# Reordered tail of the last batch group: step order, pair-move shares, low-row movers, final output and the closing MLP layers

A Trainium2 kernel in raw Bass, reviewed for correctness before it was run.

## The reference

~~~python
import numpy as np
import jax
import jax.numpy as jnp
def _softmax(x, axis=-1):
    return jax.nn.softmax(x, axis=axis)
def _gelu(x):
    return jax.nn.gelu(x, approximate=True)
def _silu(x):
    return jax.nn.silu(x)
def _sigmoid(x):
    return jax.nn.sigmoid(x)
def _layernorm(x, axis=-1, eps=1e-05):
    m = jnp.mean(x, axis=axis, keepdims=True)
    v = jnp.var(x, axis=axis, keepdims=True)
    return (x - m) / jnp.sqrt(v + eps)
def _scatter_add(tgt, idx, src, axis=0):
    return tgt.at[idx].add(src)
def _segment_sum(src, seg, n):
    return jax.ops.segment_sum(src, seg, n)
kernel_name = 'mk_dlrm_tower_d1_rec_r8_b0b5d6'
def setup_inputs(seed: int=0):
    np.random.seed(seed)
    _w = jnp.asarray
    def _rec_inputs():
        import jax
        import jax.numpy as jnp
        _tk = jax.random.key(seed)
        dense_ctx = jax.random.normal(jax.random.fold_in(_tk, 190), (2048, 16), jnp.float32)
        ids = jnp.stack([jax.random.randint(jax.random.fold_in(_tk, 200 + f), (2048,), 0, v, jnp.int32) for f, v in enumerate([1250, 125000, 12500, 1000, 1250, 1000, 1250, 1250, 1250, 1250, 12500, 1250, 1250, 1250, 12500, 12500, 12500, 1000, 12500, 12500, 1250, 1000, 12500, 1250, 1000, 1250, 1250])], axis=1)
        tbl_0 = 0.05 * jax.random.normal(jax.random.fold_in(_tk, 500 + 0), (1250, 128), jnp.float32)
        tbl_1 = 0.05 * jax.random.normal(jax.random.fold_in(_tk, 500 + 1), (125000, 128), jnp.float32)
        tbl_2 = 0.05 * jax.random.normal(jax.random.fold_in(_tk, 500 + 2), (12500, 128), jnp.float32)
        tbl_3 = 0.05 * jax.random.normal(jax.random.fold_in(_tk, 500 + 3), (1000, 128), jnp.float32)
        tbl_4 = 0.05 * jax.random.normal(jax.random.fold_in(_tk, 500 + 4), (1250, 128), jnp.float32)
        tbl_5 = 0.05 * jax.random.normal(jax.random.fold_in(_tk, 500 + 5), (1000, 128), jnp.float32)
        tbl_6 = 0.05 * jax.random.normal(jax.random.fold_in(_tk, 500 + 6), (1250, 128), jnp.float32)
        tbl_7 = 0.05 * jax.random.normal(jax.random.fold_in(_tk, 500 + 7), (1250, 128), jnp.float32)
        tbl_8 = 0.05 * jax.random.normal(jax.random.fold_in(_tk, 500 + 8), (1250, 128), jnp.float32)
        tbl_9 = 0.05 * jax.random.normal(jax.random.fold_in(_tk, 500 + 9), (1250, 128), jnp.float32)
        tbl_10 = 0.05 * jax.random.normal(jax.random.fold_in(_tk, 500 + 10), (12500, 128), jnp.float32)
        tbl_11 = 0.05 * jax.random.normal(jax.random.fold_in(_tk, 500 + 11), (1250, 128), jnp.float32)
        tbl_12 = 0.05 * jax.random.normal(jax.random.fold_in(_tk, 500 + 12), (1250, 128), jnp.float32)
        tbl_13 = 0.05 * jax.random.normal(jax.random.fold_in(_tk, 500 + 13), (1250, 128), jnp.float32)
        tbl_14 = 0.05 * jax.random.normal(jax.random.fold_in(_tk, 500 + 14), (12500, 128), jnp.float32)
        tbl_15 = 0.05 * jax.random.normal(jax.random.fold_in(_tk, 500 + 15), (12500, 128), jnp.float32)
        tbl_16 = 0.05 * jax.random.normal(jax.random.fold_in(_tk, 500 + 16), (12500, 128), jnp.float32)
        tbl_17 = 0.05 * jax.random.normal(jax.random.fold_in(_tk, 500 + 17), (1000, 128), jnp.float32)
        tbl_18 = 0.05 * jax.random.normal(jax.random.fold_in(_tk, 500 + 18), (12500, 128), jnp.float32)
        tbl_19 = 0.05 * jax.random.normal(jax.random.fold_in(_tk, 500 + 19), (12500, 128), jnp.float32)
        tbl_20 = 0.05 * jax.random.normal(jax.random.fold_in(_tk, 500 + 20), (1250, 128), jnp.float32)
        tbl_21 = 0.05 * jax.random.normal(jax.random.fold_in(_tk, 500 + 21), (1000, 128), jnp.float32)
        tbl_22 = 0.05 * jax.random.normal(jax.random.fold_in(_tk, 500 + 22), (12500, 128), jnp.float32)
        tbl_23 = 0.05 * jax.random.normal(jax.random.fold_in(_tk, 500 + 23), (1250, 128), jnp.float32)
        tbl_24 = 0.05 * jax.random.normal(jax.random.fold_in(_tk, 500 + 24), (1000, 128), jnp.float32)
        tbl_25 = 0.05 * jax.random.normal(jax.random.fold_in(_tk, 500 + 25), (1250, 128), jnp.float32)
        tbl_26 = 0.05 * jax.random.normal(jax.random.fold_in(_tk, 500 + 26), (1250, 128), jnp.float32)
        _rk = jax.random.fold_in(_tk, 7)
        W_top1 = 0.0521996 * jax.random.normal(jax.random.fold_in(_tk, 801), (367, 512), jnp.float32)
        W_top2 = 0.0441942 * jax.random.normal(jax.random.fold_in(_tk, 802), (512, 256), jnp.float32)
        W_top3 = 0.0625 * jax.random.normal(jax.random.fold_in(_tk, 803), (256, 1), jnp.float32)
        b_top1 = jnp.zeros((512,), jnp.float32)
        b_top2 = jnp.zeros((256,), jnp.float32)
        return (dense_ctx, ids, tbl_0, tbl_1, tbl_2, tbl_3, tbl_4, tbl_5, tbl_6, tbl_7, tbl_8, tbl_9, tbl_10, tbl_11, tbl_12, tbl_13, tbl_14, tbl_15, tbl_16, tbl_17, tbl_18, tbl_19, tbl_20, tbl_21, tbl_22, tbl_23, tbl_24, tbl_25, tbl_26, W_top1, b_top1, W_top2, b_top2, W_top3)
    dense_ctx, ids, tbl_0, tbl_1, tbl_2, tbl_3, tbl_4, tbl_5, tbl_6, tbl_7, tbl_8, tbl_9, tbl_10, tbl_11, tbl_12, tbl_13, tbl_14, tbl_15, tbl_16, tbl_17, tbl_18, tbl_19, tbl_20, tbl_21, tbl_22, tbl_23, tbl_24, tbl_25, tbl_26, W_top1, b_top1, W_top2, b_top2, W_top3 = _rec_inputs()
    def _L0_rec_setup():
        import jax, jax.numpy as jnp
        import numpy as np
        B, F, D = (2048, 27, 128)
        _TRIL_I, _TRIL_J = np.tril_indices(F, k=-1)
        key = jax.random.key(seed)
        features = jax.random.normal(key, (B, F, D), dtype=jnp.float32)
        return {'features': features}
    _L0_rec_all = _L0_rec_setup()
    _L0_rec_in = {k: v for k, v in _L0_rec_all.items() if k in ()}
    del _L0_rec_all
    return {'dense_ctx': dense_ctx, 'ids': ids, 'tbl_0': tbl_0, 'tbl_1': tbl_1, 'tbl_2': tbl_2, 'tbl_3': tbl_3, 'tbl_4': tbl_4, 'tbl_5': tbl_5, 'tbl_6': tbl_6, 'tbl_7': tbl_7, 'tbl_8': tbl_8, 'tbl_9': tbl_9, 'tbl_10': tbl_10, 'tbl_11': tbl_11, 'tbl_12': tbl_12, 'tbl_13': tbl_13, 'tbl_14': tbl_14, 'tbl_15': tbl_15, 'tbl_16': tbl_16, 'tbl_17': tbl_17, 'tbl_18': tbl_18, 'tbl_19': tbl_19, 'tbl_20': tbl_20, 'tbl_21': tbl_21, 'tbl_22': tbl_22, 'tbl_23': tbl_23, 'tbl_24': tbl_24, 'tbl_25': tbl_25, 'tbl_26': tbl_26, 'W_top1': W_top1, 'b_top1': b_top1, 'W_top2': W_top2, 'b_top2': b_top2, 'W_top3': W_top3}
def reference(dense_ctx, ids, tbl_0, tbl_1, tbl_2, tbl_3, tbl_4, tbl_5, tbl_6, tbl_7, tbl_8, tbl_9, tbl_10, tbl_11, tbl_12, tbl_13, tbl_14, tbl_15, tbl_16, tbl_17, tbl_18, tbl_19, tbl_20, tbl_21, tbl_22, tbl_23, tbl_24, tbl_25, tbl_26, W_top1, b_top1, W_top2, b_top2, W_top3):
    import jax
    import jax.numpy as jnp
    def _L0_rec_ref(features):
        import jax, jax.numpy as jnp
        import numpy as np
        B, F, D = (2048, 27, 128)
        _TRIL_I, _TRIL_J = np.tril_indices(F, k=-1)
        xactions = jnp.einsum('bfd,bgd->bfg', features, features)
        activations = xactions[:, _TRIL_I, _TRIL_J]
        return activations
    e = jnp.stack([tbl_0[ids[:, 0]], tbl_1[ids[:, 1]], tbl_2[ids[:, 2]], tbl_3[ids[:, 3]], tbl_4[ids[:, 4]], tbl_5[ids[:, 5]], tbl_6[ids[:, 6]], tbl_7[ids[:, 7]], tbl_8[ids[:, 8]], tbl_9[ids[:, 9]], tbl_10[ids[:, 10]], tbl_11[ids[:, 11]], tbl_12[ids[:, 12]], tbl_13[ids[:, 13]], tbl_14[ids[:, 14]], tbl_15[ids[:, 15]], tbl_16[ids[:, 16]], tbl_17[ids[:, 17]], tbl_18[ids[:, 18]], tbl_19[ids[:, 19]], tbl_20[ids[:, 20]], tbl_21[ids[:, 21]], tbl_22[ids[:, 22]], tbl_23[ids[:, 23]], tbl_24[ids[:, 24]], tbl_25[ids[:, 25]], tbl_26[ids[:, 26]]], axis=1)
    z = _L0_rec_ref(e)
    z = z.reshape(z.shape[0], -1)
    h = jnp.concatenate([z, dense_ctx], axis=1)
    h = jnp.maximum(h @ W_top1 + b_top1, 0.0)
    h = jnp.maximum(h @ W_top2 + b_top2, 0.0)
    y = h @ W_top3
    return y
_drawn_inputs = setup_inputs
def setup_inputs(seed=0):
    import zlib
    import numpy as np
    out = dict(_drawn_inputs(seed))
    spreads = {'b_top1': (0.0, 0.1), 'b_top2': (0.0, 0.1)}
    factors = {}
    for name, (base, spread) in spreads.items():
        noise = np.random.default_rng([zlib.crc32(name.encode()), seed]).standard_normal(out[name].shape)
        drawn = base * np.exp(spread * noise) if base else spread * noise
        out[name] = jnp.asarray(drawn.astype(out[name].dtype))
    for name, factor in factors.items():
        out[name] = (out[name] * factor).astype(out[name].dtype)
    return out
~~~

## The kernel before

This version passed the check below.

~~~python
from contextlib import ExitStack
import numpy as np
import concourse.bass as bass
from concourse import mybir
F32 = mybir.dt.float32
F32R = mybir.dt.float32r
I32 = mybir.dt.int32
U32 = mybir.dt.uint32
ALU = mybir.AluOpType
ACT = mybir.ActivationFunctionType
P = 128
BATCH = 2048
FEATURES = 27
DIM = 128
DENSE = 16
VOCAB = [1250, 125000, 12500, 1000, 1250, 1000, 1250, 1250, 1250, 1250, 12500, 1250, 1250, 1250,
         12500, 12500, 12500, 1000, 12500, 12500, 1250, 1000, 12500, 1250, 1000, 1250, 1250]
HIDDEN1, HIDDEN2 = 512, 256
N_HOT = [10] * 8
MOST_HOT, LEAST_HOT = max(N_HOT), min(N_HOT)
HOT = sorted(range(FEATURES), key=lambda f: (VOCAB[f], f))[:MOST_HOT]
COLD = [f for f in range(FEATURES) if f not in HOT] + HOT[LEAST_HOT:]
ORDER = COLD + HOT[:LEAST_HOT]
MOST_COLD = FEATURES - LEAST_HOT
CHUNKS_OF = [-(-VOCAB[f] // P) for f in HOT]
CHUNK_AT = [sum(CHUNKS_OF[:k]) for k in range(MOST_HOT)]
ALL_CHUNKS = sum(CHUNKS_OF)
MAX_CHUNKS = max(CHUNKS_OF)
WIDTHS = sorted(set(CHUNKS_OF))
TILES = BATCH // P
GROUP_TILES = 2
COLS = GROUP_TILES * P
GROUPS = TILES // GROUP_TILES
LAST = GROUPS - 1
STRIPS = 4
STRIP = P // STRIPS
PAIR_COLS = FEATURES - 1
BANK_ROWS = 16
PAIR_BANKS = COLS // (STRIPS * BANK_ROWS)
TILE_BANKS = PAIR_BANKS // GROUP_TILES
FILL_RING = 4
IDS_RING = 6
ONE_HOT_RING = 20
RAW_SLOTS = 4
def hot_fills(g):
    return [(k, min(2, N_HOT[g] - k)) for k in range(0, N_HOT[g], 2)]
def cold_fills(g):
    n = FEATURES - N_HOT[g]
    return [(c, min(4, n - c)) for c in range(0, n, 4)]
def order():
    steps = []
    for g in range(GROUPS):
        hot = [("hot", g, j) for j in range(len(hot_fills(g)))]
        cold = [[("cold", g, t, j) for j in range(len(cold_fills(g)))] for t in range(GROUP_TILES)]
        if g == 0:
            steps += hot[:3] + cold[0] + hot[3:] + [("pairs", g, 0)] + cold[1][:2] + [("pairs", g, 1)] + cold[1][2:]
        else:
            b = g - 1
            steps += [hot[0]] + ([("layer3", b - 1)] if b > 0 else [])
            steps += [("pairs", b, 2), hot[1], ("pairs", b, 3), hot[2]] + cold[0][:2] + [hot[3]] + cold[0][2:4]
            steps += hot[4:] + cold[0][4:] + [("layer1", b), ("pairs", g, 0)] + cold[1][:2]
            steps += [("layer2", b, 0), ("pairs", g, 1)] + cold[1][2:]
            if g < LAST:
                steps.append(("layer2", b, 1))
    return steps + [("pairs", LAST, 2), ("layer2", LAST - 1, 1), ("pairs", LAST, 3), ("layer3", LAST - 1)]
STEPS = order()
def numbered(*kinds):
    return {step: n for n, step in enumerate(s for s in STEPS if s[0] in kinds)}
FILL = numbered("hot", "cold")
HOT_FILL = numbered("hot")
COLD_FILL = numbered("cold")
BANK = numbered("pairs")
NEXT_HOT = {a: b for a, b in zip(list(HOT_FILL), list(HOT_FILL)[1:])}
def strips_of(engine, g, bank):
    alone = {("dve", 1): range(STRIPS), ("act", 1): range(0)} if g == LAST else {
        ("act", 2): range(STRIPS), ("dve", 2): range(0)}
    shared = range(2) if engine == "dve" else range(2, STRIPS)
    return tuple(alone.get((engine, bank), shared))
def moved_through(engine, number):
    return sum(1 for _, g, bank in list(BANK)[:max(number, 0)] if strips_of(engine, g, bank))
def halves(k):
    n = CHUNKS_OF[k]
    return (0, n // 2), (n // 2, n)
def one_hot_parts():
    found, chunk = {}, 0
    for step in HOT_FILL:
        k0, n = hot_fills(step[1])[step[2]]
        for k in range(k0, k0 + n):
            for half, (c0, c1) in enumerate(halves(k)):
                found[step, k, half] = len(found), chunk
                chunk += c1 - c0
    return found
PARTS = one_hot_parts()
PART_ENDS = [first + halves(k)[half][1] - halves(k)[half][0] for (_, k, half), (_, first) in PARTS.items()]
def runs_of(step):
    k0, n = hot_fills(step[1])[step[2]]
    widths = CHUNKS_OF[k0:k0 + n]
    return [(w, widths.index(w), widths.index(w) + widths.count(w)) for w in sorted(set(widths))]
def localised_through(n):
    return sum(len(runs_of(step)) for step in list(HOT_FILL)[:n + 1])
def parts_through(step):
    return max(number for (s, _, _), (number, _) in PARTS.items() if s == step) + 1
def parts_in_the_way(end):
    return sum(1 for last in ([0] + PART_ENDS)[:-1] if last < end - ONE_HOT_RING)
PAIRS = FEATURES * (FEATURES - 1) // 2
CHUNKS = -(-(PAIRS + DENSE) // P)
HIGH = FEATURES - STRIPS * CHUNKS
LOW_SLOTS = -(-(HIGH - 1) // STRIPS)
SLOTS = LOW_SLOTS + CHUNKS
K2 = HIDDEN1 // P
M2 = HIDDEN2 // P
Z_MOVES = HIGH
def place(i):
    strip = (i - 1) % STRIPS
    return strip, SLOTS - len(range(strip, PAIR_COLS, STRIPS)) + (i - 1) // STRIPS
def homes():
    filled = {i: i for i in range(HIGH, FEATURES)}
    found = {}
    def put(name, n, high):
        strip, slot = place(high)
        found[name] = strip, slot - LOW_SLOTS, filled[high]
        filled[high] += n
    put(0, DENSE, STRIP - DENSE)
    for low in reversed(range(1, HIGH)):
        put(low, low, min(filled, key=lambda i: (filled[i], i)))
    assert all(PAIR_COLS <= n <= STRIP for n in filled.values())
    return found
HOMES = homes()
ALL_LOWS = list(range(1, HIGH)) + [0]
def lows_by(engine, t):
    return ALL_LOWS[("sp", "pool").index(engine)::2]
def contraction_rows():
    def pair(i, j):
        hi, lo = max(ORDER[i], ORDER[j]), min(ORDER[i], ORDER[j])
        return hi * (hi - 1) // 2 + lo
    rows = [None] * (CHUNKS * P)
    for i in range(1, FEATURES):
        if i < HIGH:
            strip, chunk, first = HOMES[i]
        else:
            strip, chunk, first = place(i)[0], place(i)[1] - LOW_SLOTS, 0
        at = chunk * P + STRIP * strip + first
        rows[at:at + i] = [pair(i, j) for j in range(i)]
    strip, chunk, first = HOMES[0]
    at = chunk * P + STRIP * strip + first
    rows[at:at + DENSE] = range(PAIRS, PAIRS + DENSE)
    return rows
def wait_count(engine, semaphore, count):
    if count > 0:
        engine.wait_ge(semaphore, count)
def build(nc, ids, ids_hot, tables, dense, w1, w2, vectors_dram, out):
    with ExitStack() as ctx:
        def sb(name, shape, dtype=F32):
            return ctx.enter_context(nc.sbuf_tensor(name, shape, dtype))
        def sem(name):
            return ctx.enter_context(nc.semaphore(name))
        ids_sb = sb("ids_sb", [P, TILES * FEATURES], I32)
        rows = sb("rows", [P, GROUP_TILES, MOST_COLD, DIM])
        hot_ids = sb("hot_ids", [P, IDS_RING, 2 * COLS], I32)
        table_hi = sb("table_hi", [P, ALL_CHUNKS, DIM], F32R)
        table_lo = sb("table_lo", [P, ALL_CHUNKS, DIM], F32R)
        one_hot = sb("one_hot", [P, ONE_HOT_RING, COLS], F32R)
        first_row_int = sb("first_row_int", [P, len(WIDTHS)], I32)
        first_row = sb("first_row", [P, len(WIDTHS)])
        ident = sb("ident", [P, P])
        et = sb("et", [P, COLS, FEATURES])
        w1_sb = sb("w1_sb", [P, CHUNKS, HIDDEN1])
        w2_sb = sb("w2_sb", [P, K2, HIDDEN2])
        vectors = sb("vectors", [P, K2 + 2 * M2])
        b1_sb, b2_sb, w3_sb = vectors[:, 0:K2], vectors[:, K2:K2 + M2], vectors[:, K2 + M2:K2 + 2 * M2]
        y_row = sb("y_row", [1, COLS])
        work = sb("work", [P, max(SLOTS + K2 + M2, (RAW_SLOTS - 1) * MAX_CHUNKS * DIM // COLS), COLS])
        pair_cols = work[:, 0:SLOTS, :]
        low_cols, zt = work[:, 0:LOW_SLOTS, :], work[:, LOW_SLOTS:SLOTS, :]
        h1, h2 = work[:, SLOTS:SLOTS + K2, :], work[:, SLOTS + K2:SLOTS + K2 + M2, :]
        work_flat = work[:, :, :].rearrange("p a b -> p (a b)")
        raw = [work_flat[:, s * MAX_CHUNKS * DIM:(s + 1) * MAX_CHUNKS * DIM] for s in range(RAW_SLOTS - 1)]
        raw.append(w1_sb[:, :, :].rearrange("p a b -> p (a b)"))
        fill_ps = [ctx.enter_context(nc.psum_tensor(f"fill_ps{i}", [P, 512], F32)) for i in range(FILL_RING)]
        pair_ps = [ctx.enter_context(nc.psum_tensor(f"pair_ps{i}", [P, 512], F32)) for i in range(2)]
        mlp_ps = [ctx.enter_context(nc.psum_tensor(f"mlp_ps{i}", [P, 512], F32)) for i in range(2)]
        y_ps = [mlp_ps[0][STRIP * t:STRIP * t + 1, COLS:COLS + P] for t in range(GROUP_TILES)]
        y_last_ps = [pair_ps[t][0:1, 0:P] for t in range(GROUP_TILES)]
        first_ids_in = sem("first_ids_in")
        ids_in = sem("ids_in")
        rows_in = [[sem(f"rows_in{t}_{j}") for j in range(-(-MOST_COLD // 4))] for t in range(GROUP_TILES)]
        hot_ids_in = [sem(f"hot_ids_in{s}") for s in range(IDS_RING)]
        raw_in = [sem(f"raw_in{s}") for s in range(RAW_SLOTS)]
        hi_made = sem("hi_made")
        lo_made = sem("lo_made")
        hot_made = sem("hot_made")
        hot_used = sem("hot_used")
        consts = sem("consts")
        ident_ok = sem("ident_ok")
        first_row_ok = sem("first_row_ok")
        hot_ids_local = sem("hot_ids_local")
        cold_full = sem("cold_full")
        fill_moved = sem("fill_moved")
        pair_full = sem("pair_full")
        pair_moved_v = sem("pair_moved_v")
        pair_moved_a = sem("pair_moved_a")
        zt_clear = sem("zt_clear")
        z_in = sem("z_in")
        z_last_in = [sem(f"z_last_in{t}") for t in range(GROUP_TILES)]
        z_last_by_pool = [sem(f"z_last_by_pool{t}") for t in range(GROUP_TILES)]
        w_in = sem("w_in")
        h1_full = sem("h1_full")
        h1_done = sem("h1_done")
        h2_full = sem("h2_full")
        h2_done = sem("h2_done")
        y_full = sem("y_full")
        y_done = sem("y_done")
        stored = sem("stored")
        N_W = CHUNKS + 3
        block = ctx.enter_context(nc.Block())
        def wait_moved(engine, number):
            wait_count(engine, pair_moved_v, moved_through("dve", number))
            wait_count(engine, pair_moved_a, moved_through("act", number))
        def complete_zt(engine, g, c0, c1, lows, landed):
            wait_moved(engine, BANK["pairs", g, c1 // (COLS // PAIR_BANKS) - 1] + 1)
            for low in lows:
                strip, chunk, first = HOMES[low]
                row = STRIP * strip + first
                if low == 0:
                    engine.dma_start(zt[row:row + DENSE, chunk, c0:c1],
                                     dense[:, g * COLS + c0:g * COLS + c1]).then_inc(landed, 16)
                else:
                    from_row, slot = STRIP * place(low)[0], place(low)[1]
                    engine.dma_start(zt[row:row + low, chunk, c0:c1],
                                     low_cols[from_row:from_row + low, slot, c0:c1]).then_inc(landed, 16)
        def gathered(g, t, j):
            return 16 * sum(cold_fills(i)[j][1] for i in range(g + 1) if j < len(cold_fills(i)))
        def mlp_psum(m):
            return mlp_ps[m // 2][:, (m % 2) * COLS:(m % 2 + 1) * COLS]
        def raw_table(k):
            return raw[k % RAW_SLOTS][:, 0:CHUNKS_OF[k] * DIM].rearrange("p (c d) -> p c d", d=DIM)
        def load_hot_ids(engine, step):
            _, g, j = step
            k0, n = hot_fills(g)[j]
            slot = HOT_FILL[step] % IDS_RING
            engine.dma_start(hot_ids[:, slot, 0:n * COLS],
                             ids_hot[g, k0 * COLS:(k0 + n) * COLS].partition_broadcast(P)
                             ).then_inc(hot_ids_in[slot], 16)
        def move_pairs(engine, g, bank, strips, moved, copy):
            if not strips:
                return
            engine.wait_ge(pair_full, BANK["pairs", g, bank] + 1)
            for s in strips:
                frm = pair_ps[bank % 2][STRIP * s:STRIP * s + PAIR_COLS, 0:BANK_ROWS * PAIR_COLS].rearrange(
                    "p (r g) -> p g r", r=BANK_ROWS)
                at = bank // TILE_BANKS * P + s * STRIP + bank % TILE_BANKS * BANK_ROWS
                for q in range(STRIPS):
                    last = copy(pair_cols[STRIP * q:STRIP * q + PAIR_COLS, place(q + 1)[1]:, at:at + BANK_ROWS],
                                frm[:, q::STRIPS, :])
            last.then_inc(moved, 1)
        @block.sync
        def _(sp):
            def load_table(k):
                wait_count(sp, lo_made, k - RAW_SLOTS + 1)
                sp.dma_start(raw[k % RAW_SLOTS][:, 0:CHUNKS_OF[k] * DIM],
                             tables[HOT[k]].rearrange("(p c) d -> p (c d)", p=P)).then_inc(raw_in[k % RAW_SLOTS], 16)
            sp.dma_start(ids_sb[:, 0:FEATURES], ids[:, 0:FEATURES]).then_inc(first_ids_in, 16)
            for k in range(3):
                load_table(k)
            sp.dma_start(ids_sb[:, FEATURES:], ids[:, FEATURES:]).then_inc(ids_in, 16)
            for k in range(3, MOST_HOT):
                load_table(k)
            def store(g):
                sp.wait_ge(y_done, g + (GROUP_TILES if g == LAST else 1))
                sp.dma_start(out[0:1, g * COLS:(g + 1) * COLS], y_row[0:1, :]).then_inc(stored, 16)
            fills = list(HOT_FILL)
            for step in STEPS:
                if step[0] == "hot" and HOT_FILL[step] + IDS_RING < len(fills):
                    sp.wait_ge(hot_made, parts_through(step))
                    load_hot_ids(sp, fills[HOT_FILL[step] + IDS_RING])
                elif step[0] == "pairs" and step[2] == PAIR_BANKS - 1 and step[1] < LAST:
                    complete_zt(sp, step[1], 0, COLS, ALL_LOWS, z_in)
                elif step == ("pairs", LAST, 1):
                    complete_zt(sp, LAST, 0, P, lows_by("sp", 0), z_last_in[0])
                elif step == ("pairs", LAST, PAIR_BANKS - 1):
                    complete_zt(sp, LAST, P, COLS, lows_by("sp", 1), z_last_in[1])
                if step[0] == "pairs" and step[1] > 0 and step[2] == PAIR_BANKS - 1:
                    store(step[1] - 1)
            store(LAST)
            sp.wait_ge(stored, 16 * GROUPS)
        @block.gpsimd
        def _(pool):
            for n, width in enumerate(WIDTHS):
                nc.gpsimd.iota(first_row_int[:, n:n + 1], pattern=[[0, 1]], base=0,
                               channel_multiplier=width).then_inc(consts, 1)
            nc.gpsimd.memset(ident[:, :], 0.0).then_inc(ident_ok, 1)
            pool.wait_ge(ident_ok, 1)
            nc.gpsimd.affine_select(out=ident[:, :], in_=ident[:, :], compare_op=ALU.not_equal, fill=1.0, base=0,
                                    pattern=[[-1, P]], channel_multiplier=1).then_inc(ident_ok, 1)
            pool.wait_ge(first_ids_in, 16)
            for g in range(GROUPS):
                for t in range(GROUP_TILES):
                    tile = g * GROUP_TILES + t
                    if tile == 1:
                        pool.wait_ge(ids_in, 16)
                    for j, (c0, n) in enumerate(cold_fills(g)):
                        if g > 0:
                            freed = ("cold", g - 1, t, min(j, len(cold_fills(g - 1)) - 1))
                            pool.wait_ge(cold_full, COLD_FILL[freed] + 1)
                        for c in range(c0, c0 + n):
                            f = COLD[c]
                            nc.gpsimd.indirect_dma_start(
                                out=rows[:, t, c, :], out_offset=None, in_=tables[f],
                                in_offset=bass.IndirectOffsetOnAxis(
                                    ap=ids_sb[:, tile * FEATURES + f:tile * FEATURES + f + 1].bitcast(U32), axis=0),
                            ).then_inc(rows_in[t][j], 16)
            complete_zt(pool, LAST, 0, P, lows_by("pool", 0), z_last_by_pool[0])
            complete_zt(pool, LAST, P, COLS, lows_by("pool", 1), z_last_by_pool[1])
        @block.tensor
        def _(pe):
            def fill_bank(step):
                n = FILL[step]
                wait_count(pe, fill_moved, n + 1 - FILL_RING)
                return fill_ps[n % FILL_RING]
            def transposes(step):
                _, g, t, j = step
                c0, n = cold_fills(g)[j]
                pe.wait_ge(rows_in[t][j], gathered(g, t, j))
                bank = fill_bank(step)
                for c in range(n):
                    last = nc.tensor.transpose(bank[:, c * P:(c + 1) * P], rows[:, t, c0 + c, :], ident[:, :])
                last.then_inc(cold_full, 1)
            def look_up(step):
                _, g, j = step
                k0, n = hot_fills(g)[j]
                bank = fill_bank(step)
                for k in range(k0, k0 + n):
                    if all(N_HOT[i] <= k for i in range(g)):
                        pe.wait_ge(hi_made, k + 1)
                        pe.wait_ge(lo_made, k + 1)
                    to = bank[:, (k - k0) * COLS:(k - k0 + 1) * COLS]
                    for half, (c0, c1) in enumerate(halves(k)):
                        part, first = PARTS[step, k, half]
                        pe.wait_ge(hot_made, part + 1)
                        for c in range(c0, c1):
                            hot = one_hot[:, (first + c - c0) % ONE_HOT_RING, :]
                            nc.tensor.matmul(to, table_hi[:, CHUNK_AT[k] + c, :], hot, start=(c == 0), stop=False)
                            last = nc.tensor.matmul(to, table_lo[:, CHUNK_AT[k] + c, :], hot,
                                                    start=False, stop=(c == CHUNKS_OF[k] - 1))
                        last.then_inc(hot_used, 1)
            def row_pairs(step):
                _, g, bank = step
                t = bank // TILE_BANKS
                if bank % TILE_BANKS == 0:
                    pe.wait_ge(fill_moved, 1 + max(FILL["cold", g, t, len(cold_fills(g)) - 1],
                                                   FILL["hot", g, len(hot_fills(g)) - 1]))
                wait_moved(pe, BANK[step] - 1)
                for r in range(BANK_ROWS):
                    for s in range(STRIPS):
                        row = t * P + s * STRIP + bank % TILE_BANKS * BANK_ROWS + r
                        last = nc.tensor.matmul(
                            pair_ps[bank % 2][32 * s:32 * s + PAIR_COLS, r * PAIR_COLS:(r + 1) * PAIR_COLS],
                            et[:, row, 0:FEATURES - 1], et[:, row, 1:FEATURES], start=True, stop=True)
                last.then_inc(pair_full, 1)
            def layer1(g):
                if g == 0:
                    pe.wait_ge(w_in, 16 * N_W)
                pe.wait_ge(z_in, (g + 1) * (16 * Z_MOVES))
                wait_count(pe, y_done, g)
                for m in range(K2):
                    for c in range(CHUNKS):
                        last = nc.tensor.matmul(mlp_psum(m), w1_sb[:, c, m * P:(m + 1) * P], zt[:, c, :],
                                                start=(c == 0), stop=(c == CHUNKS - 1))
                    if m % 2 == 1:
                        last.then_inc(h1_full, 1)
            def layer1_last(t):
                pe.wait_ge(z_last_in[t], 16 * (Z_MOVES - len(lows_by("pool", t))))
                pe.wait_ge(z_last_by_pool[t], 16 * len(lows_by("pool", t)))
                for m in range(K2):
                    for c in range(CHUNKS):
                        last = nc.tensor.matmul(fill_ps[m][:, t * P:(t + 1) * P], w1_sb[:, c, m * P:(m + 1) * P],
                                                zt[:, c, t * P:(t + 1) * P], start=(c == 0), stop=(c == CHUNKS - 1))
                    last.then_inc(h1_full, 1)
            def layer2(g, m):
                for c in range(K2):
                    if m == 0:
                        pe.wait_ge(h1_done, g * K2 + max(c, 1) + 1)
                    last = nc.tensor.matmul(mlp_ps[m][:, 0:COLS], w2_sb[:, c, m * P:(m + 1) * P], h1[:, c, :],
                                            start=(c == 0), stop=(c == K2 - 1))
                last.then_inc(h2_full, 1)
            def layer2_last(t):
                for m in range(M2):
                    for c in range(K2):
                        if m == 0:
                            pe.wait_ge(h1_done, (LAST + t) * K2 + c + 1)
                        last = nc.tensor.matmul(mlp_ps[m][:, t * P:(t + 1) * P], w2_sb[:, c, m * P:(m + 1) * P],
                                                h1[:, c, t * P:(t + 1) * P], start=(c == 0), stop=(c == K2 - 1))
                    last.then_inc(h2_full, 1)
            def layer3(g):
                for c in range(M2):
                    pe.wait_ge(h2_done, g * M2 + c + 1)
                    for t in range(GROUP_TILES):
                        last = nc.tensor.matmul(y_ps[t], w3_sb[:, c:c + 1], h2[:, c, t * P:(t + 1) * P],
                                                start=(c == 0), stop=(c == M2 - 1))
                last.then_inc(y_full, 1)
            def layer3_last(t):
                wait_moved(pe, len(BANK))
                for c in range(M2):
                    pe.wait_ge(h2_done, (LAST + t) * M2 + c + 1)
                    last = nc.tensor.matmul(y_last_ps[t], w3_sb[:, c:c + 1], h2[:, c, t * P:(t + 1) * P],
                                            start=(c == 0), stop=(c == M2 - 1))
                last.then_inc(y_full, 1)
            pe.wait_ge(ident_ok, 2)
            for step in STEPS:
                if step[0] == "hot":
                    look_up(step)
                elif step[0] == "cold":
                    transposes(step)
                elif step[0] == "pairs":
                    row_pairs(step)
                elif step[0] == "layer1":
                    layer1(step[1])
                elif step[0] == "layer2":
                    layer2(step[1], step[2])
                else:
                    layer3(step[1])
            pe.wait_ge(fill_moved, len(FILL))
            layer1_last(0)
            pe.wait_ge(y_done, LAST)
            layer2_last(0)
            layer1_last(1)
            layer3_last(0)
            layer2_last(1)
            layer3_last(1)
        @block.scalar
        def _(act):
            for step in list(HOT_FILL)[:IDS_RING]:
                load_hot_ids(act, step)
            def load_weights(step):
                if step[0] == "cold" and step[1:3] == (0, 1) and step[3] < CHUNKS:
                    c = step[3]
                    act.wait_ge(lo_made, MOST_HOT)
                    act.dma_start(w1_sb[:, c, :], w1[c * P:(c + 1) * P, :]).then_inc(w_in, 16)
                elif step in (("hot", 1, 2), ("hot", 1, 3)):
                    c = K2 // 2 * (step[2] - 2)
                    act.dma_start(w2_sb[:, c:c + K2 // 2, :], w2[c * P:(c + K2 // 2) * P, :].rearrange(
                        "(c p) n -> p c n", p=P)).then_inc(w_in, 16)
                    if c == 0:
                        act.dma_start(vectors[:, :], vectors_dram).then_inc(w_in, 16)
            def make_high(k):
                act.wait_ge(raw_in[k % RAW_SLOTS], 16 * (k // RAW_SLOTS + 1))
                nc.scalar.copy(table_hi[:, CHUNK_AT[k]:CHUNK_AT[k] + CHUNKS_OF[k], :],
                               raw_table(k)).then_inc(hi_made, 1)
            def move_cold(step):
                _, g, t, j = step
                c0, n = cold_fills(g)[j]
                act.wait_ge(cold_full, COLD_FILL[step] + 1)
                nc.scalar.copy(et[:, t * P:(t + 1) * P, c0:c0 + n].rearrange("p r f -> p f r"),
                               fill_ps[FILL[step] % FILL_RING][:, 0:n * P].rearrange("p (f r) -> p f r", f=n)
                               ).then_inc(fill_moved, 1)
            def move_hot(step):
                _, g, j = step
                k0, n = hot_fills(g)[j]
                slot = ORDER.index(HOT[k0])
                if j == 0:
                    wait_count(act, pair_full, g * PAIR_BANKS)
                act.wait_ge(hot_used, parts_through(step))
                nc.scalar.copy(et[:, :, slot:slot + n].rearrange("p r f -> p f r"),
                               fill_ps[FILL[step] % FILL_RING][:, 0:n * COLS].rearrange("p (f r) -> p f r", f=n)
                               ).then_inc(fill_moved, 1)
            def relu1(g, m):
                act.wait_ge(h1_full, g * (K2 // 2) + m // 2 + 1)
                nc.scalar.activation(h1[:, m, :], mlp_psum(m), ACT.Relu, bias=b1_sb[:, m:m + 1]).then_inc(h1_done, 1)
            def relu1_last(t, m):
                act.wait_ge(h1_full, LAST * (K2 // 2) + t * K2 + m + 1)
                nc.scalar.activation(h1[:, m, t * P:(t + 1) * P], fill_ps[m][:, t * P:(t + 1) * P], ACT.Relu,
                                     bias=b1_sb[:, m:m + 1]).then_inc(h1_done, 1)
            def relu2(g, m):
                act.wait_ge(h2_full, g * M2 + m + 1)
                nc.scalar.activation(h2[:, m, :], mlp_ps[m][:, 0:COLS], ACT.Relu,
                                     bias=b2_sb[:, m:m + 1]).then_inc(h2_done, 1)
            def relu2_last(t, m):
                act.wait_ge(h2_full, (LAST + t) * M2 + m + 1)
                nc.scalar.activation(h2[:, m, t * P:(t + 1) * P], mlp_ps[m][:, t * P:(t + 1) * P], ACT.Relu,
                                     bias=b2_sb[:, m:m + 1]).then_inc(h2_done, 1)
            def pairs(step):
                _, g, bank = step
                if bank == 0:
                    if g == 0:
                        act.wait_ge(zt_clear, 1)
                    wait_count(act, z_in, g * (16 * Z_MOVES))
                move_pairs(act, g, bank, strips_of("act", g, bank), pair_moved_a, nc.scalar.copy)
            def output(g):
                act.wait_ge(y_full, g + 1)
                wait_count(act, stored, 16 * g)
                nc.scalar.copy(y_row[0:1, 0:P], y_ps[0])
                nc.scalar.copy(y_row[0:1, P:COLS], y_ps[1]).then_inc(y_done, 1)
            early = []
            for k in range(4):
                make_high(k)
            for step in STEPS:
                if step[0] == "hot":
                    if step[1] == 0:
                        for k in range(2 * step[2] + 4, min(2 * step[2] + 6, MOST_HOT)):
                            make_high(k)
                    if step[1] > 0 and step[2] < 2:
                        early.append(step)
                        continue
                    move_hot(step)
                    load_weights(step)
                elif step[0] == "cold":
                    move_cold(step)
                    load_weights(step)
                elif step[0] == "pairs":
                    pairs(step)
                    if step[2] == PAIR_BANKS - 1:
                        for filled in early:
                            move_hot(filled)
                        early = []
                        if step[1] > 0:
                            output(step[1] - 1)
                elif step[0] == "layer1":
                    if step[1] == 0:
                        act.wait_ge(w_in, 16 * N_W)
                    for m in range(K2):
                        relu1(step[1], m)
                elif step[0] == "layer2":
                    relu2(step[1], step[2])
            for m in range(K2):
                relu1_last(0, m)
            for m in range(M2):
                relu2_last(0, m)
            for m in range(K2):
                relu1_last(1, m)
            for m in range(M2):
                relu2_last(1, m)
        @block.vector
        def _(dve):
            dve.wait_ge(consts, len(WIDTHS))
            nc.vector.tensor_copy(first_row[:, :], first_row_int[:, :]).then_inc(first_row_ok, 1)
            dve.wait_ge(first_row_ok, 1)
            def make_low(k):
                c0, c1 = CHUNK_AT[k], CHUNK_AT[k] + CHUNKS_OF[k]
                dve.wait_ge(raw_in[k % RAW_SLOTS], 16 * (k // RAW_SLOTS + 1))
                dve.wait_ge(hi_made, k + 1)
                nc.vector.tensor_tensor(table_lo[:, c0:c1, :], raw_table(k), table_hi[:, c0:c1, :].bitcast(F32),
                                        ALU.subtract).then_inc(lo_made, 1)
            def localise_ids(step):
                slot = HOT_FILL[step] % IDS_RING
                dve.wait_ge(hot_ids_in[slot], 16 * (HOT_FILL[step] // IDS_RING + 1))
                for width, k0, k1 in runs_of(step):
                    ids = hot_ids[:, slot, k0 * COLS:k1 * COLS]
                    n = WIDTHS.index(width)
                    nc.vector.tensor_scalar(ids.bitcast(F32), ids, first_row[:, n:n + 1], None, ALU.subtract
                                            ).then_inc(hot_ids_local, 1)
            def make_one_hots(step, k):
                slot = HOT_FILL[step] % IDS_RING
                k0 = hot_fills(step[1])[step[2]][0]
                ids = hot_ids[:, slot, (k - k0) * COLS:(k - k0 + 1) * COLS].bitcast(F32)
                dve.wait_ge(hot_ids_local, localised_through(HOT_FILL[step]))
                for half, (c0, c1) in enumerate(halves(k)):
                    part, first = PARTS[step, k, half]
                    wait_count(dve, hot_used, parts_in_the_way(first + c1 - c0))
                    wait_count(dve, hot_made, part)
                    for c in range(c0, c1):
                        last = nc.vector.tensor_scalar(one_hot[:, (first + c - c0) % ONE_HOT_RING, :], ids,
                                                       float(c), None, ALU.is_equal)
                    last.then_inc(hot_made, 1)
            def output_last(t):
                dve.wait_ge(y_full, LAST + t + 1)
                nc.vector.tensor_copy(y_row[0:1, t * P:(t + 1) * P], y_last_ps[t]).then_inc(y_done, 1)
            def tables_of(step):
                k0, n = hot_fills(step[1])[step[2]]
                return range(k0, k0 + n)
            localise_ids(("hot", 0, 0))
            for step in HOT_FILL:
                if step[1] == 0:
                    for k in tables_of(step):
                        make_low(k)
                        make_one_hots(step, k)
                        if k == tables_of(step)[0]:
                            localise_ids(NEXT_HOT[step])
            dve.wait_ge(lo_made, MOST_HOT)
            nc.vector.memset(zt, 0.0).then_inc(zt_clear, 1)
            dve.wait_ge(zt_clear, 1)
            for step in STEPS:
                if step[0] == "hot" and NEXT_HOT.get(step, ("hot", 0, 0))[1] > 0:
                    following = NEXT_HOT[step]
                    for k in tables_of(following):
                        make_one_hots(following, k)
                        if k == tables_of(following)[0] and following in NEXT_HOT:
                            localise_ids(NEXT_HOT[following])
                elif step[0] == "pairs":
                    _, g, bank = step
                    if bank == 0:
                        wait_count(dve, z_in, g * (16 * Z_MOVES))
                    move_pairs(dve, g, bank, strips_of("dve", g, bank), pair_moved_v, nc.vector.tensor_copy)
            dve.wait_ge(stored, 16 * LAST)
            for t in range(GROUP_TILES):
                output_last(t)
def kernel(**inputs):
    import concourse.bacc as bacc
    from concourse.bass_utils import run_bass_kernel_spmd
    nc = bacc.Bacc("TRN2", target_bir_lowering=False, num_devices=1)
    arrays = {}
    def dram(name, array):
        array = np.ascontiguousarray(array)
        arrays[name] = array
        return nc.dram_tensor(name, array.shape, mybir.dt.from_np(array.dtype), kind="ExternalInput").ap()
    def by_tile(columns):
        n = columns.shape[1]
        return columns.reshape(P, TILES, n).transpose(2, 1, 0).reshape(n, BATCH)
    ids_np = np.asarray(inputs["ids"])
    hot_np = by_tile(ids_np[:, HOT]).reshape(MOST_HOT, GROUPS, COLS).transpose(1, 0, 2).reshape(GROUPS, MOST_HOT * COLS)
    ids = dram("ids_d", ids_np.reshape(P, TILES * FEATURES))
    ids_hot = dram("ids_hot_d", hot_np)
    tables = []
    for f in range(FEATURES):
        rows = np.asarray(inputs[f"tbl_{f}"])
        if f in HOT:
            rows = np.concatenate([rows, np.zeros((-len(rows) % P, DIM), rows.dtype)])
        tables.append(dram(f"tbl_{f}_d", rows))
    dense = dram("dense_d", by_tile(np.asarray(inputs["dense_ctx"])))
    w1_np = np.zeros((CHUNKS * P, HIDDEN1), np.float32)
    for row, source in enumerate(contraction_rows()):
        if source is not None:
            w1_np[row] = inputs["W_top1"][source]
    w1 = dram("w1_d", w1_np)
    w2 = dram("w2_d", inputs["W_top2"])
    vectors = dram("vectors_d", np.concatenate(
        [np.asarray(inputs[name]).reshape(-1, P).T for name in ("b_top1", "b_top2", "W_top3")], axis=1))
    out = nc.dram_tensor("out_d", (1, BATCH), F32, kind="ExternalOutput").ap()
    build(nc, ids, ids_hot, tables, dense, w1, w2, vectors, out)
    result = run_bass_kernel_spmd(nc, [arrays], core_ids=[0])
    return np.ascontiguousarray(result.results[0]["out_d"].reshape(TILES, P).T).reshape(BATCH, 1)
~~~

## The change

The change shortens the end of the kernel. In the last group all pair banks run before the previous group's second layer. The moves out of PSUM are re-divided between VectorE and ScalarE, and the second tile's low-row DMAs are spread over the pool, act and sp queues. After the loop, first-layer work for both tiles is issued ahead of second-layer work, so TensorE does not idle while ScalarE applies each relu. VectorE takes over the output copy of group `LAST - 1`.

~~~diff
--- before.py
+++ after.py
@@ -57,13 +57,14 @@
         else:
             b = g - 1
             steps += [hot[0]] + ([("layer3", b - 1)] if b > 0 else [])
             steps += [("pairs", b, 2), hot[1], ("pairs", b, 3), hot[2]] + cold[0][:2] + [hot[3]] + cold[0][2:4]
-            steps += hot[4:] + cold[0][4:] + [("layer1", b), ("pairs", g, 0)] + cold[1][:2]
-            steps += [("layer2", b, 0), ("pairs", g, 1)] + cold[1][2:]
+            steps += hot[4:] + cold[0][4:] + [("layer1", b), ("pairs", g, 0)]
             if g < LAST:
-                steps.append(("layer2", b, 1))
-    return steps + [("pairs", LAST, 2), ("layer2", LAST - 1, 1), ("pairs", LAST, 3), ("layer3", LAST - 1)]
+                steps += cold[1][:2] + [("layer2", b, 0), ("pairs", g, 1)] + cold[1][2:] + [("layer2", b, 1)]
+            else:
+                steps += cold[1][:-1] + [("pairs", g, 1), cold[1][-1], ("pairs", g, 2), ("pairs", g, 3)]
+    return steps + [("layer2", LAST - 1, 0), ("layer2", LAST - 1, 1)]
 STEPS = order()
 def numbered(*kinds):
     return {step: n for n, step in enumerate(s for s in STEPS if s[0] in kinds)}
 FILL = numbered("hot", "cold")
@@ -71,12 +72,14 @@
 COLD_FILL = numbered("cold")
 BANK = numbered("pairs")
 NEXT_HOT = {a: b for a, b in zip(list(HOT_FILL), list(HOT_FILL)[1:])}
 def strips_of(engine, g, bank):
-    alone = {("dve", 1): range(STRIPS), ("act", 1): range(0)} if g == LAST else {
-        ("act", 2): range(STRIPS), ("dve", 2): range(0)}
-    shared = range(2) if engine == "dve" else range(2, STRIPS)
-    return tuple(alone.get((engine, bank), shared))
+    if g == LAST:
+        shares = {"dve": (STRIPS, STRIPS, 0, STRIPS - 1), "act": (0, 0, STRIPS, 1)}
+    else:
+        shares = {"dve": (2, 2, 0, 2), "act": (2, 2, STRIPS, 2)}
+    n = shares[engine][bank]
+    return tuple(range(n) if engine == "dve" else range(STRIPS - n, STRIPS))
 def moved_through(engine, number):
     return sum(1 for _, g, bank in list(BANK)[:max(number, 0)] if strips_of(engine, g, bank))
 def halves(k):
     n = CHUNKS_OF[k]
@@ -127,9 +130,10 @@
     return found
 HOMES = homes()
 ALL_LOWS = list(range(1, HIGH)) + [0]
 def lows_by(engine, t):
-    return ALL_LOWS[("sp", "pool").index(engine)::2]
+    movers = (("sp", "pool"), ("pool", "act", "sp", "pool", "act"))[t]
+    return [low for n, low in enumerate(ALL_LOWS) if movers[n % len(movers)] == engine]
 def contraction_rows():
     def pair(i, j):
         hi, lo = max(ORDER[i], ORDER[j]), min(ORDER[i], ORDER[j])
         return hi * (hi - 1) // 2 + lo
@@ -420,13 +424,14 @@
                 else:
                     layer3(step[1])
             pe.wait_ge(fill_moved, len(FILL))
             layer1_last(0)
+            layer3(LAST - 1)
+            layer1_last(1)
             pe.wait_ge(y_done, LAST)
             layer2_last(0)
-            layer1_last(1)
+            layer2_last(1)
             layer3_last(0)
-            layer2_last(1)
             layer3_last(1)
         @block.scalar
         def _(act):
             for step in list(HOT_FILL)[:IDS_RING]:
@@ -511,25 +516,25 @@
                     if step[2] == PAIR_BANKS - 1:
                         for filled in early:
                             move_hot(filled)
                         early = []
-                        if step[1] > 0:
+                        if 0 < step[1] < LAST:
                             output(step[1] - 1)
+                        elif step[1] == LAST:
+                            complete_zt(act, LAST, P, COLS, lows_by("act", 1), z_last_in[1])
                 elif step[0] == "layer1":
                     if step[1] == 0:
                         act.wait_ge(w_in, 16 * N_W)
                     for m in range(K2):
                         relu1(step[1], m)
                 elif step[0] == "layer2":
                     relu2(step[1], step[2])
-            for m in range(K2):
-                relu1_last(0, m)
-            for m in range(M2):
-                relu2_last(0, m)
-            for m in range(K2):
-                relu1_last(1, m)
-            for m in range(M2):
-                relu2_last(1, m)
+            for t in range(GROUP_TILES):
+                for m in range(K2):
+                    relu1_last(t, m)
+            for t in range(GROUP_TILES):
+                for m in range(M2):
+                    relu2_last(t, m)
         @block.vector
         def _(dve):
             dve.wait_ge(consts, len(WIDTHS))
             nc.vector.tensor_copy(first_row[:, :], first_row_int[:, :]).then_inc(first_row_ok, 1)
@@ -589,8 +594,12 @@
                     _, g, bank = step
                     if bank == 0:
                         wait_count(dve, z_in, g * (16 * Z_MOVES))
                     move_pairs(dve, g, bank, strips_of("dve", g, bank), pair_moved_v, nc.vector.tensor_copy)
+            dve.wait_ge(y_full, LAST)
+            dve.wait_ge(stored, 16 * (LAST - 1))
+            nc.vector.tensor_copy(y_row[0:1, 0:P], y_ps[0])
+            nc.vector.tensor_copy(y_row[0:1, P:COLS], y_ps[1]).then_inc(y_done, 1)
             dve.wait_ge(stored, 16 * LAST)
             for t in range(GROUP_TILES):
                 output_last(t)
 def kernel(**inputs):
~~~

## The check

The check is the build for the chip, then a run in the instruction-level simulator with its race detector on. The run must end, and the outputs must be finite and agree with the reference within bounds. The ways it can end:

A. it passes
B. a data race: two accesses to the same memory (SBUF, PSUM or DRAM) that nothing orders, a PSUM bank conflict among them
C. a semaphore race: a wait that different increments can meet, or an increment or clear that is not ordered with a wait and can change what the wait sees
D. deadlock or hang: instructions wait on each other for ever, whether the build finds the cycle, the simulator stops, or the run times out
E. NaN or inf turns up in an output or on the way
F. wrong values: finite, but they differ from the reference by more than the check allows
G. a read of memory that was never written or still holds another tile's data, or an access out of bounds
H. the build refuses the kernel: no space, an operand or instruction that the hardware rules do not allow, or a check of the builder such as low-precision accumulation
I. the chip stops the program with an error

## The review, before the run

Sizes: GROUPS 8, LAST 7, K2 4, M2 2, 15 low moves, 5 hot fills and 5 cold fills per tile.

**Step order.** Group 7 now ends `cold(7,1,0..3), pairs 1, cold(7,1,4), pairs 2, pairs 3, layer2(6,0), layer2(6,1)`. `pairs(7,2)` waits for `fill_moved` of `cold(7,1,4)`. ScalarE reaches that move unblocked, because it has no strips in banks 0 and 1. No cycle found.

**Shares.** Bank 3 gives dve strips 0–2 and act strip 3. Banks 0 and 1 are dve only, and bank 2 is act only. Each bank is covered once, the shared bank is split by quadrant, and `moved_through` derives its counts from the same function.

**Low rows.** Tile 0 has sp 8 and pool 7. Tile 1 has pool 6, act 6 and sp 3. `layer1_last(1)` waits for 16·9 on `z_last_in[1]`, which is all of sp plus act, and 16·6 on the pool semaphore. Two queues increment `z_last_in[1]`, but its only wait needs the full total. Each mover first waits for both engines' moves of bank (7,3).

**y path.** Act does outputs 0–5 and dve does output 6 after `y_full >= 7` and `stored >= 96`. That orders the seventh `y_done` after the sixth and protects `y_row`. `layer2_last(0)` overwrites `mlp_ps[0]` only after `y_done >= 7`. `store(6)` and `store(7)` still match.

**h1 and h2 in SBUF.** `relu1_last(0)` writes h1 after `layer1_last(0)`, which follows `layer2(6,1)` on PE. `relu2_last(0)` writes h2 after `layer2_last(0)`, which follows `layer3(6)`. The counts 29..36 on `h1_done` and 15..18 on `h2_done` agree with the new ScalarE order.

**PSUM banks in the tail: least trusted.** `layer1_last(t)` writes `fill_ps[m][:, t*P:(t+1)*P]`, so both tiles share the four fill banks on all 128 partitions. `relu1_last(0, m)` reads columns 0–127 of bank m, and `layer1_last(1)` writes columns 128–255 of it.

In the old order `layer2_last(0)` stood between them. Its `pe.wait_ge(h1_done, (LAST + t) * K2 + c + 1)` reached 32, so every tile-0 relu had finished reading. The new order is `layer1_last(0)`, `layer3(LAST - 1)`, `layer1_last(1)`.

The `layer3` call waits only for `h2_done >= 14`. That is `relu2(6,1)`, which ScalarE runs before `relu1_last(0, 0)`. The z semaphores say nothing about it either, since act issues its DMAs still earlier. Nothing orders the tile-0 relu reads with PE's tile-1 writes of the same banks.

The second layer repeats the pattern. `layer2_last(1)` writes `mlp_ps[m][:, P:2P]` while `relu2_last(0, m)` may still read columns 0–127. PE's strongest wait there is `h1_done >= 36`, signalled by `relu1_last(1, 3)`, which ScalarE now runs before `relu2_last(0, 0)`. The old order had `layer3_last(0)` between, waiting for `h2_done` 15 and 16.

Disjoint columns do not help: the Trainium skill's "PSUM — Partial Sum Buffer" page puts collisions at bank × quadrant, whatever the addresses. The rest of the kernel respects that. `layer1` signals only after both halves of a bank (`if m % 2 == 1`), `layer2` waits with `max(c, 1)` before reusing bank 0, and `y_last_ps` uses two separate banks.

By likely timing the relus finish before PE returns to their banks, so values would probably be right. A detector that works from semaphore ordering should still report the pair. One that compares only bytes or simulated times might not.

**Numerics and operands.** Operand shapes and dtypes keep forms already used. VectorE copying PSUM partition 32 to `y_row` partition 0 is legal. The start flag on the second half of a bank clears bits, not data, and nothing accumulates across the halves.

Chances: A 24, B 66, C 4, D 2, E 0.5, F 1.5, G 1, H 0.5, I 0.5.

Forecast: B.

## The result

The version failed with a data race.

~~~text
PsumBankConflict: PSUM bank conflict (core 0): PE WRITE(fill_ps0) and the earlier Activation READ(fill_ps0) both use PSUM bank 0, partitions 0-31, and nothing orders them: the earlier instruction is Activation instruction #503 and engine PE is only synchronized with Activation instructions through #502. Two engines may not access one 2048-byte PSUM bank within the same 32-partition quadrant at the same time, reads included and whether or not their bytes overlap (here partitions 0-127 on Activation and 0-127 on PE): the bank is one single-ported RAM per partition and the hardware does not arbitrate. On trn2 the NEFF runs to completion and NRT reports TRAINIUM_NC_ERROR_TYPE_PSUM_COLLISION (NRT_EXEC_COMPLETED_WITH_ERR, code 1004), a colliding read can return corrupted data and a colliding Activation or DVE write is mostly dropped; measured for every pairing of a PE write, an Activation read or write and a DVE read or write in one block, clean across quadrants and across banks. Order the two with a semaphore wait, or put them on different banks. (neuron-cc's scheduler fences such pairs, in a pass concourse does not run; Tile serializes the accesses to each PSUM bank.)
Prior Instruction I-6447 : ACT Activation wait:S[h1_full]>=15 out=[dt.float32@work_set+1792:[[3840, 128], [1, 128]]] in=[dt.float32@fill_ps0_set:[[512, 128], [1, 128]], dt.float32@vectors_set:[[8, 128], [1, 1]], 1, 0] func=ActivationFunctionType.Relu  update:S[h1_done]++1
Current Instruction I-5659 :  PE Matmult wait:S[z_last_by_pool1]>=96 out=[dt.float32@fill_ps0_set+128:[[512, 128], [1, 128]]] in=[dt.float32@work_set+1152:[[3840, 128], [1, 128]], dt.float32@w1_sb_set:[[1536, 128], [1, 128]]] start_tensor_calc=True stop_tensor_calc=False tile_size=(128, 128) tile_position=(0, 0) 
~~~

## The repair

A later version passed the same check. Against the failing version:

~~~diff
--- before.py
+++ after.py
@@ -236,6 +236,10 @@
             return 16 * sum(cold_fills(i)[j][1] for i in range(g + 1) if j < len(cold_fills(i)))
         def mlp_psum(m):
             return mlp_ps[m // 2][:, (m % 2) * COLS:(m % 2 + 1) * COLS]
+        def h1_last_psum(t, m):
+            return fill_ps[2 * t + m // 2][:, (m % 2) * P:(m % 2 + 1) * P]
+        def h2_last_psum(t, m):
+            return (mlp_ps, fill_ps)[t][m][:, 0:P]
         def raw_table(k):
             return raw[k % RAW_SLOTS][:, 0:CHUNKS_OF[k] * DIM].rearrange("p (c d) -> p c d", d=DIM)
         def load_hot_ids(engine, step):
@@ -377,9 +381,10 @@
                 pe.wait_ge(z_last_by_pool[t], 16 * len(lows_by("pool", t)))
                 for m in range(K2):
                     for c in range(CHUNKS):
-                        last = nc.tensor.matmul(fill_ps[m][:, t * P:(t + 1) * P], w1_sb[:, c, m * P:(m + 1) * P],
+                        last = nc.tensor.matmul(h1_last_psum(t, m), w1_sb[:, c, m * P:(m + 1) * P],
                                                 zt[:, c, t * P:(t + 1) * P], start=(c == 0), stop=(c == CHUNKS - 1))
-                    last.then_inc(h1_full, 1)
+                    if m % 2 == 1:
+                        last.then_inc(h1_full, 1)
             def layer2(g, m):
                 for c in range(K2):
                     if m == 0:
@@ -392,7 +397,7 @@
                     for c in range(K2):
                         if m == 0:
                             pe.wait_ge(h1_done, (LAST + t) * K2 + c + 1)
-                        last = nc.tensor.matmul(mlp_ps[m][:, t * P:(t + 1) * P], w2_sb[:, c, m * P:(m + 1) * P],
+                        last = nc.tensor.matmul(h2_last_psum(t, m), w2_sb[:, c, m * P:(m + 1) * P],
                                                 h1[:, c, t * P:(t + 1) * P], start=(c == 0), stop=(c == K2 - 1))
                     last.then_inc(h2_full, 1)
             def layer3(g):
@@ -472,8 +477,8 @@
                 act.wait_ge(h1_full, g * (K2 // 2) + m // 2 + 1)
                 nc.scalar.activation(h1[:, m, :], mlp_psum(m), ACT.Relu, bias=b1_sb[:, m:m + 1]).then_inc(h1_done, 1)
             def relu1_last(t, m):
-                act.wait_ge(h1_full, LAST * (K2 // 2) + t * K2 + m + 1)
-                nc.scalar.activation(h1[:, m, t * P:(t + 1) * P], fill_ps[m][:, t * P:(t + 1) * P], ACT.Relu,
+                act.wait_ge(h1_full, (LAST + t) * (K2 // 2) + m // 2 + 1)
+                nc.scalar.activation(h1[:, m, t * P:(t + 1) * P], h1_last_psum(t, m), ACT.Relu,
                                      bias=b1_sb[:, m:m + 1]).then_inc(h1_done, 1)
             def relu2(g, m):
                 act.wait_ge(h2_full, g * M2 + m + 1)
@@ -481,7 +486,7 @@
                                      bias=b2_sb[:, m:m + 1]).then_inc(h2_done, 1)
             def relu2_last(t, m):
                 act.wait_ge(h2_full, (LAST + t) * M2 + m + 1)
-                nc.scalar.activation(h2[:, m, t * P:(t + 1) * P], mlp_ps[m][:, t * P:(t + 1) * P], ACT.Relu,
+                nc.scalar.activation(h2[:, m, t * P:(t + 1) * P], h2_last_psum(t, m), ACT.Relu,
                                      bias=b2_sb[:, m:m + 1]).then_inc(h2_done, 1)
             def pairs(step):
                 _, g, bank = step
~~~

## Which parts matter

Each of these was run through the same check:

- only the part of the repair at lines 239 to 239 (from `def raw_table(k):`) of the failing version: failed with a data race, as before
- the repair without its part at lines 380 to 382 (from `last = nc.tensor.matmul(fill_ps[m][:, t * P:(t + 1) * P], w1_sb[:, c, `) of the failing version: failed with a data race, as before
- the repair without its part at lines 395 to 395 (from `last = nc.tensor.matmul(mlp_ps[m][:, t * P:(t + 1) * P], w2_sb[:, c, m`) of the failing version: failed with a data race ("PsumBankConflict: PSUM bank conflict (core 0): Activation READ(mlp_ps0) and the earlier PE WRITE(mlp_ps0) both use PSUM bank 6, partitions 0-31, and nothing orders them: the earlier instruction is PE instruction #3964 and engine Activation is only synchronized with PE instructions through #3956. Two engines may not access one 2048-byte PSUM bank within the same 32-partition quadrant at the same time, reads included and whether or not their bytes overlap (here partitions 0-127 on PE and 0-127 on Activation): the bank is one single-ported RAM per partition")
- the repair without its part at lines 475 to 476 (from `act.wait_ge(h1_full, LAST * (K2 // 2) + t * K2 + m + 1)`) of the failing version: deadlocked ("DeadlockException: Deadlock detected! / simulate(): machine quiescent with 47 timeline(s) still parked — deadlock: /   core 0 I-287: parked on SemWait { wait: SyncWait { sync_type: semaphore, id: 147, ant_name: Some("y_done"), wait_mode: sem_ge_imm, wait_value: Some(9), wait_reg: None }, receive_overhead_ns: 0 }")
- the repair without its part at lines 484 to 484 (from `nc.scalar.activation(h2[:, m, t * P:(t + 1) * P], mlp_ps[m][:, t * P:(`) of the failing version: gave wrong values ("output 0 (2048, 1): relative error 1.948e-01 (under 2e-2 is asked for); farthest at (1391, 0): -0.11555153876543045 for 0.1145298182964325")

## Why

**The fault.** In the closing phase, PE returns to a PSUM bank for tile 1 with no wait on ScalarE's read of tile 0 from that bank.

`layer1_last(t)` writes `fill_ps[m][:, t * P:(t + 1) * P]`, and `relu1_last(t, m)` reads the same slice. Both tiles therefore share bank m, in different columns, on all 128 partitions. Before the change PE ran `layer1_last(0)`, `layer2_last(0)`, `layer1_last(1)`. The waits in `layer2_last(0)` on `h1_done` reach (7+0)·4+3+1 = 32, so all four tile-0 relus were done first. The change runs `layer1_last(0)`, `layer3(LAST - 1)`, `layer1_last(1)`. The `layer3` call waits for `h2_done` up to 6·2+1+1 = 14, which `relu2(6, 1)` supplies.

**The message.** The Activation read waits for `h1_full` ≥ 15 = 7·2+0+0+1, so it is `relu1_last(0, 0)`. The PE write goes to `fill_ps0_set+128` and waits for `z_last_by_pool1` ≥ 96 = 16·6, so it opens `layer1_last(1)`. On ScalarE, `relu2(6, 1)` stands directly before `relu1_last(0, 0)`. That fits PE being synchronised through #502 but not with #503.

**A second race of the same kind.** `layer2_last(1)` now comes before `layer3_last(0)`, whose `h2_done` waits for 15 and 16 used to cover `relu2_last(0, *)`. ScalarE also now runs `relu1_last(1, *)` before `relu2_last(0, *)`, so `h1_done` no longer covers them. The repair without lines 395 to 395 shows this race on `mlp_ps0`. The numbers fit: #3956 would end `layer2_last(0)` for m = 0, four matmuls for m = 1 follow, and four more for tile 1, m = 0, end at #3964.

**The repair.** It keeps the new order and separates the banks.
- `h1_last_psum` puts tile 0 in `fill_ps` 0 and 1, and tile 1 in 2 and 3. Left out on the write side (380 to 382), the race remains.
- Outputs m = 0 and 1 now share a bank, so `h1_full` rises only after the odd m. The total becomes 14+4 = 18, and the relus wait for 15 to 18.
- With the old relu lines (475 to 476), the code has ScalarE reach `relu1_last(1, 0)`, which waits for 19. PE has by then issued its last `h1_full` increment, in `layer1_last(1)`, and stands later in its order, in `layer2_last(1)`, waiting for `h1_done` 33. SP, in `store(LAST)`, waits for `y_done` 9, the wait the tool printed.
- `h2_last_psum` leaves tile 0 in `mlp_ps` and moves tile 1 to `fill_ps` 0 and 1. PE has already waited for `h1_done` 32 there, so the tile-0 relus are out of those banks.
- Without the matching read (484), tile 1 reads `mlp_ps` columns 128 to 255, last written by group 6's `layer2`. The farthest output, 1391 = 86·16+15, belongs to tile 15, the last group's tile 1, as expected.
- The helpers alone (239) change nothing.

This is a cure, not a silencing: the conflicting accesses no longer use the same bank. The new `strips_of` shares, the new low-row movers and VectorE's output copy are untouched by the repair and pass with it.

**Not settled.** The failing version stopped at the first race, so the second was seen only in the part run, although the code for that pair is the same. No run shows whether the values would have been right, or whether the accesses overlapped in time. Restoring the old PE and ScalarE order would also restore the waits, at the cost of the overlap (not run in this version).

## On a chip

Yes, if the two accesses meet in time: the Trainium skill's page "PSUM — Partial Sum Buffer" reports a `PSUM_COLLISION`, status 1004 and wrong data in colliding reads for a TensorE write against a ScalarE read in one bank and quadrant, even in disjoint columns. The code permits the meeting, but no run shown establishes that it happens.

## The review in hindsight

The review was right about the cause and the letter. The deciding step was asking which semaphore value stood between `layer1_last(0)` and `layer1_last(1)` in the new PE order. It found `h2_done` ≥ 14, which `relu2(6,1)` raises before `relu1_last(0, 0)`, and z semaphores that say nothing about the relus. It also found the second race on `mlp_ps`, which a part run later confirmed.

One remark was unsound: "By likely timing the relus finish before PE returns to their banks, so values would probably be right." For `mlp_ps[0]` the code points the other way on the timing; no run settles the values. The first matmul of `layer2_last(1)` itself waits for `h1_done` ≥ 33, while `relu2_last(0, 0)` stands on ScalarE after `relu1_last(1, 3)`, the relu that makes it 36. The run without lines 395 to 395 names the PE write as the earlier access. Citing the strongest wait, 36, was enough to show that the pair is unordered; for the guess about timing, the wait on entering the bank, 33, was the one to use. The forecast did not depend on this.

## What to carry to other kernels

When calls on one engine are reordered for overlap, list the waits inside each call that moved and find every buffer those waits protected for other calls. For each PSUM bank, compare the wait before the next write with the semaphore value that each earlier reader raises when it is done. Count by bank and 32-partition quadrant: disjoint columns give no protection. When a repair moves outputs to other banks or packs two into one, move the increments, the wait values and the write and read addresses together, because leaving one side behind gave a race, a deadlock or wrong values here.
